# A change to a kernel

A Trainium2 kernel in Tile for eight cores. Each change is traced through the code before it is run; then its result is given, and at the end why.

## The inputs

From the reference program:

~~~python
kernel_name = 'mk_conv_attn_hybrid_d2_conv_nchw256_r2_8e67aa'
~~~

The reference program's inputs, by name, type and shape, before any split over the cores:

~~~text
x: bfloat16 [2, 128, 32, 32]
L0_conv_gn_weight: bfloat16 [128]
L0_conv_gn_bias: bfloat16 [128]
L0_conv_qkv_weight: bfloat16 [384, 128]
L0_conv_out_weight: bfloat16 [128, 128]
L0_conv_out_bias: bfloat16 [128]
L1_attn_Wk: bfloat16 [128, 128]
L1_attn_bk: bfloat16 [128]
L1_attn_Wq: bfloat16 [128, 128]
L1_attn_bq: bfloat16 [128]
L1_attn_Wv: bfloat16 [128, 128]
L1_attn_bv: bfloat16 [128]
L1_attn_Wr: bfloat16 [128, 128]
L1_attn_br: bfloat16 [128]
L1_ffn_Wr: bfloat16 [128, 8]
L1_ffn_br: bfloat16 [8]
L1_ffn_ln_g: bfloat16 [8, 128]
L1_ffn_ln_b: bfloat16 [8, 128]
L1_ffn_W1: bfloat16 [8, 128, 512]
L1_ffn_b1: bfloat16 [8, 512]
L1_ffn_W2: bfloat16 [8, 512, 128]
L1_ffn_b2: bfloat16 [8, 128]
~~~

## The kernel

This version passes the check below.

~~~python
import math
import ml_dtypes
import numpy as np
import concourse.bass as bass
from concourse import mybir
AF = mybir.ActivationFunctionType
ALU = mybir.AluOpType
AX = mybir.AxisListType
BF = mybir.dt.bfloat16
F32 = mybir.dt.float32
I32 = mybir.dt.int32
RG = [list(range(8))]
EPS = 1e-5
SAFE = 1e30
HALF_BITS = int(np.float32(0.5).view(np.int32))
def input_shard_spec():
    return {}
def kernel(tc, ins, outs):
    nc = tc.nc
    out = outs[0]
    PE, ACT, DVE, POOL, SP = (mybir.EngineType.PE, mybir.EngineType.Activation, mybir.EngineType.DVE,
                              mybir.EngineType.Pool, mybir.EngineType.SP)
    eye = np.eye(128, dtype=np.float32)
    hmask = np.kron(np.eye(8), np.ones((16, 16))).astype(np.float32)
    one0 = np.zeros((128, 128), np.float32)
    one0[0, :] = 1.0
    cb = np.concatenate([eye, np.ones((128, 128), np.float32), one0, hmask], axis=1)
    cbf_d = nc.inline_tensor(cb.astype(ml_dtypes.bfloat16), name="cbf")
    gmask = np.kron(np.eye(16), np.full((8, 8), 1.0 / 8192)).astype(np.float32)
    hm4 = np.kron(np.eye(4), np.ones((32, 1))).astype(np.float32)
    cfm = np.concatenate([gmask, hm4, hm4 / math.sqrt(128.0), np.full((128, 2), -0.5, np.float32), np.full((128, 1), EPS, np.float32),
                          np.full((128, 5), 1.0, np.float32)], axis=1)
    cf_d = nc.inline_tensor(cfm, name="cf32")
    with (
        tc.sbuf_pool(name="const", bufs=1) as cp,
        tc.sbuf_pool(name="work", bufs=2) as wp,
        tc.psum_pool(name="psT", bufs=4) as psT,
        tc.psum_pool(name="psM", bufs=4) as psM,
        tc.manual_schedule(engines={PE, ACT, DVE, POOL}),
    ):
        def mm_tile(shape, dt=F32):
            return psM.tile(shape, dt, name="mm", tag="mm")
        def bank(shape):
            return psT.tile(shape, F32, name="t", tag="t")
        def nosync(a, b):
            tc.add_manual_dep(a.ins, b.ins.name,
                              mybir.DependencyInfo(mybir.DependencyClass.NoSync, mybir.DependencyReason.DATA),
                              reason="engine order")
        x_sb = [cp.tile([128, 1024], BF, name=f"x{b}") for b in range(2)]
        xv = ins["x"][:].rearrange("b c h w -> b c (h w)")
        cbf = cp.tile([128, 512], BF, name="cbf_sb")
        qkvw = cp.tile([32, 4, 3, 128], BF, name="qkvw")
        rows = cp.tile([32, 128], BF, name="rows")
        rows2 = cp.tile([32, 128], BF, name="rows2")
        row0 = cp.tile([128, 2, 128], BF, name="row0")
        cf = cp.tile([128, 144], F32, name="cf_sb")
        wsm = cp.tile([128, 5, 128], BF, name="wsm")
        w1_sb = cp.tile([128, 8, 512], BF, name="w1_sb")
        w2_sb = cp.tile([128, 8, 512], BF, name="w2_sb")
        xo = cp.tile([128, 2, 128], BF, name="xo")
        b1_sb = cp.tile([128, 512], BF, name="b1_sb")
        wr_sb = cp.tile([128, 8], BF, name="wr_sb")
        fbr = cp.tile([128, 8], BF, name="fbr")
        b2_sb = cp.tile([8, 128], BF, name="b2_sb")
        ez = [cp.tile([128, 4, 2, 48], BF, name=f"ez{b}") for b in range(2)]
        va = [cp.tile([128, 8, 17], BF, name=f"va{b}") for b in range(2)]
        identf = cp.tile([128, 128], F32, name="identf")
        wrf = cp.tile([128, 8], F32, name="wrf")
        V = [cp.tile([128, 8, 4, 33], BF, name=f"v{b}") for b in range(2)]
        ident, onesb, one0b = cbf[:, 0:128], cbf[:, 128:256], cbf[:, 256:384]
        hmask3 = cbf[:, 384:512].rearrange("p (h v) -> p h v", h=8)
        gmaskf, mhalf, epst = cf[:, 0:128], cf[:, 136:138], cf[:, 138:139]
        onesf = cf[:, 139:140]
        nc.sync.dma_start(out=x_sb[0][:], in_=xv[0])
        nc.scalar.dma_start(out=cbf[:, 0:128], in_=cbf_d[:, 0:128])
        nc.scalar.dma_start(out=qkvw[:], in_=ins["L0_conv_qkv_weight"][:].rearrange("(n t d) c -> d n t c", n=4, t=3))
        nc.scalar.preload_act_table_set("natural_log_exp_and_others")
        zz = cp.tile([128, 640], BF, name="zz")
        nc.vector.memset(zz[:], 0.0)
        def spin(n):
            w = bank([128, 512])
            for _ in range(n):
                nc.tensor.matmul(w[:], lhsT=zz[:, 0:128], rhs=zz[:, 128:640], start=True, stop=True)
        nc.vector.memset(rows[:], 0.0)
        nc.vector.memset(rows2[:], 0.0)
        nc.vector.memset(row0[:], 0.0)
        nc.vector.memset(b1_sb[:], 0.0)
        nc.sync.dma_start(out=cf[:], in_=cf_d[:])
        for i, n in enumerate(["L0_conv_gn_weight", "L0_conv_gn_bias"]):
            nc.sync.dma_start(out=rows[i : i + 1, :], in_=ins[n][:].unsqueeze(0))
        nc.sync.dma_start(out=x_sb[1][:], in_=xv[1])
        nc.sync.dma_start(out=cbf[:, 128:512], in_=cbf_d[:, 128:512])
        for i, n in enumerate(["L0_conv_out_weight", "L1_attn_Wk", "L1_attn_Wq", "L1_attn_Wv", "L1_attn_Wr"]):
            nc.sync.dma_start(out=wsm[:, i, :], in_=ins[n][:])
        nc.sync.dma_start(out=rows2[8:16, :], in_=ins["L1_ffn_ln_g"][:])
        nc.sync.dma_start(out=rows2[16:24, :], in_=ins["L1_ffn_ln_b"][:])
        nc.sync.dma_start(out=wr_sb[:], in_=ins["L1_ffn_Wr"][:])
        nc.sync.dma_start(out=fbr[:], in_=ins["L1_ffn_br"][:].unsqueeze(0).broadcast_to([128, 8]))
        nc.sync.dma_start(out=b2_sb[:], in_=ins["L1_ffn_b2"][:])
        nc.sync.dma_start(out=b1_sb[0:8, :], in_=ins["L1_ffn_b1"][:])
        for hf in range(2):
            nc.sync.dma_start(out=w1_sb[:, 4 * hf : 4 * hf + 4, :],
                              in_=ins["L1_ffn_W1"][4 * hf : 4 * hf + 4].rearrange("e d h -> d e h"))
        for hf in range(2):
            nc.sync.dma_start(out=w2_sb[:, 4 * hf : 4 * hf + 4, :].rearrange("p e (hc d) -> p e hc d", hc=4),
                              in_=ins["L1_ffn_W2"][4 * hf : 4 * hf + 4].rearrange("e (p hc) d -> p e hc d", hc=4))
        pid = nc.gpsimd.partition_id()
        for i, n in enumerate(["L1_attn_br", "L1_attn_bv"]):
            nc.gpsimd.dma_start(out=rows2[i : i + 1, :], in_=ins[n][:].unsqueeze(0))
        nc.gpsimd.dma_start(out=row0[0:1, 0, :], in_=ins["L0_conv_out_bias"][:].unsqueeze(0))
        nc.gpsimd.dma_start(out=row0[0:1, 1, :], in_=ins["L1_attn_bq"][:].unsqueeze(0))
        def own(b):
            nc.gpsimd.tensor_copy(
                out=xo[:, b, :].unsqueeze(2),
                in_=x_sb[b][:].rearrange("p (d j) -> p d j", j=8)[:, :, bass.ds(pid, 1)])
        own(0)
        def pool_fill():
            own(1)
            for b in range(2):
                nc.gpsimd.memset(V[b][:, :, :, 32:33], 1.0)
            nc.gpsimd.tensor_copy(out=identf[:], in_=ident)
        def pool_fill2():
            for b in range(2):
                nc.gpsimd.memset(ez[b][:], 0.0)
                nc.gpsimd.memset(va[b][:, :, 16:17], 1.0)
        def pool_late():
            nc.gpsimd.tensor_copy(out=wrf[:], in_=wr_sb[:])
        G = cp.tile([128, 4, 128], BF, name="G")
        wvT = cp.tile([128, 128], BF, name="wvT")
        cols = cp.tile([128, 32], F32, name="cols")
        gbb = cp.tile([128, 1], BF, name="gbb")
        beta = cp.tile([128, 5], F32, name="beta")
        INV = 1.0 / math.sqrt(128.0)
        def s_w1():
            pt = mm_tile([128, 32], BF)
            nc.tensor.transpose(pt[:], rows[:], ident[0:32, 0:32])
            nc.vector.tensor_copy(out=cols[:], in_=pt[:])
            yield
            pgm = mm_tile([128, 4, 128])
            for h in range(4):
                nc.tensor.matmul(pgm[:, h, :], lhsT=qkvw[:, h, 0, :], rhs=qkvw[:, h, 1, :], start=True, stop=True)
            pt = mm_tile([128, 4, 32], BF)
            for h in range(4):
                nc.tensor.transpose(pt[:, h, :], qkvw[:, h, 2, :], ident[0:32, 0:32])
            nc.scalar.activation(out=G[:], in_=pgm[:], func=AF.Copy, scale=INV)
            pv = pt
            nc.vector.tensor_copy(out=gbb[:], in_=cols[:, 1:2])
            nc.vector.tensor_copy(out=wvT[:], in_=pv[:].rearrange("c h d -> c (h d)"))
            yield
            pt = mm_tile([128, 5])
            nc.tensor.matmul(pt[:, 0:1], lhsT=wvT[:], rhs=gbb[:], start=True, stop=True)
            for h in range(4):
                nc.tensor.matmul(pt[:, 1 + h : 2 + h], lhsT=G[:, h, :], rhs=gbb[:], start=True, stop=True)
            yield
            nc.vector.tensor_copy(out=beta[:], in_=pt[:])
            yield
        QK, XN, ON, T1, PKQ, ALLP, QT, R2, PAY = ([None, None] for _ in range(9))
        bad = cp.tile([128, 2], F32, name="bad")
        zr = [cp.tile([128, 4], F32, name=f"zr{b}") for b in range(2)]
        PT = [cp.tile([128, 8, 4, 128], BF, name=f"pT{b}") for b in range(2)]
        JUNK = cp.tile([128, 2, 1024], BF, name="junk")
        def s_gn(b):
            mv = wp.tile([128, 2], F32, name="gmv")
            gs = wp.tile([128, 6], F32, name="gs")
            nc.scalar.activation(out=JUNK[:, 0, :], in_=x_sb[b][:], func=AF.Square, accum_out=mv[:, 1:2])
            if b == 1:
                yield
            nc.vector.tensor_scalar(out=JUNK[:, 1, :], in0=x_sb[b][:], scalar1=1.0, scalar2=0.0, op0=ALU.mult, op1=ALU.add,
                                    accum_out=mv[:, 0:1])
            yield
            pg = mm_tile([128, 2])
            nc.tensor.matmul(pg[:], lhsT=gmaskf, rhs=mv[:], start=True, stop=True)
            yield
            nc.vector.tensor_copy(out=gs[:, 0:2], in_=pg[:])
            nc.vector.scalar_tensor_tensor(out=gs[:, 2:3], in0=gs[:, 0:1], scalar=gs[:, 0:1], in1=gs[:, 1:2],
                                           op0=ALU.mult, op1=ALU.subtract)
            xno = wp.tile([128, 128], BF, name="xno")
            xn = wp.tile([128, 1024], BF, name="xn")
            qk = wp.tile([128, 4, 128], BF, name="qk")
            QK[b], XN[b] = qk, xn
            half = [(xn[:, 512 * i : 512 * i + 512], x_sb[b][:, 512 * i : 512 * i + 512]) for i in range(2)]
            if b == 0:
                nc.scalar.activation(out=gs[:, 3:4], in_=gs[:, 2:3], func=AF.Ln, scale=-1.0, bias=epst)
                nc.scalar.activation(out=gs[:, 3:4], in_=gs[:, 3:4], func=AF.Exp, scale=-0.5)
            else:
                nc.gpsimd.tensor_scalar(out=gs[:, 3:4], in0=gs[:, 2:3], scalar1=-1.0, scalar2=EPS, op0=ALU.mult, op1=ALU.add)
                nc.gpsimd.tensor_tensor(out=gs[:, 3:4], in0=gs[:, 3:4], in1=mhalf[:, 0:1], op=ALU.pow)
            yield
            nc.vector.tensor_scalar(out=gs[:, 3:4], in0=gs[:, 3:4], scalar1=cols[:, 0:1], scalar2=None, op0=ALU.mult)
            nc.vector.tensor_scalar(out=xno[:], in0=xo[:, b, :], scalar1=gs[:, 0:1], scalar2=gs[:, 3:4], op0=ALU.subtract, op1=ALU.mult)
            nc.vector.tensor_scalar(out=half[0][0], in0=half[0][1], scalar1=gs[:, 0:1], scalar2=gs[:, 3:4],
                                    op0=ALU.subtract, op1=ALU.mult)
            yield
            ps = [mm_tile([128, 1, 128]), mm_tile([128, 3, 128])]
            for h in range(4):
                nc.tensor.matmul(ps[min(h, 1)][:, max(h - 1, 0), :], lhsT=G[:, h, :], rhs=xno[:], start=True, stop=True)
            for i in range(2):
                if b == 0 and i == 0:
                    nc.scalar.activation(out=qk[:, 0, :], in_=ps[0][:, 0, :], func=AF.Identity, bias=beta[:, 1:2])
                elif i == 0:
                    nc.vector.tensor_scalar(out=qk[:, 0, :], in0=ps[0][:, 0, :], scalar1=beta[:, 1:2], scalar2=None, op0=ALU.add)
                else:
                    nc.vector.tensor_tensor(out=qk[:, 1:4, :], in0=ps[1][:],
                                            in1=beta[:, 2:5].unsqueeze(2).broadcast_to([128, 3, 128]), op=ALU.add)
            yield
            nc.vector.tensor_scalar(out=half[1][0], in0=half[1][1], scalar1=gs[:, 0:1], scalar2=gs[:, 3:4],
                                    op0=ALU.subtract, op1=ALU.mult)
            yield
        def s_v(b):
            xn, v = XN[b], V[b]
            for i in range(2):
                pv = mm_tile([128, 4, 128])
                for t in range(4):
                    kt = 4 * i + t
                    nc.tensor.matmul(pv[:, t, :], lhsT=xn[:, 128 * kt : 128 * kt + 128], rhs=wvT[:],
                                     start=True, stop=True)
                yield
                nc.vector.tensor_copy(out=v[:, 4 * i : 4 * i + 4, :, 0:32], in_=pv[:].rearrange("p t (h d) -> p t h d", h=4))
                yield
        def s_t(b):
            xn, qk = XN[b], QK[b]
            for kt in range(8):
                t = bank([128, 4, 128])
                nc.tensor.matmul(t[:], lhsT=xn[:, 128 * kt : 128 * kt + 128], rhs=qk[:], start=True, stop=True)
                nc.scalar.activation(out=PT[b][:, kt, :, :], in_=t[:], func=AF.Exp)
                yield
        def pv_mm(po, pt_sb, v, kts):
            for kt in kts:
                for h in range(4):
                    nc.tensor.matmul(po[:, h, :], lhsT=pt_sb[:, kt, h, :], rhs=v[:, kt, h, :],
                                     start=(kt == 0 and h == 0), stop=(kt == 7 and h == 3))
        def normalise(po, on, check=None):
            rc = wp.tile([128, 4], F32, name="rc")
            nc.vector.reciprocal(rc[:].unsqueeze(2), po[:, :, 32:33])
            nc.vector.tensor_tensor(out=on[:], in0=po[:, :, 0:32], in1=rc[:].unsqueeze(2).broadcast_to([128, 4, 32]), op=ALU.mult)
            if check is not None:
                nc.vector.tensor_tensor(out=check[:].unsqueeze(2), in0=po[:, :, 32:33], in1=rc[:].unsqueeze(2), op=ALU.max)
        def s_pv(b):
            po = mm_tile([128, 4, 33])
            for i in range(2):
                pv_mm(po, PT[b], V[b], range(4 * i, 4 * i + 4))
                yield
            on = wp.tile([128, 4, 32], BF, name="on")
            normalise(po, on, zr[b])
            PAY[b] = wp.tile([128, 18], F32, name="pay")
            nc.vector.tensor_reduce(out=PAY[b][:, 17:18], in_=zr[b][:], axis=AX.X, op=ALU.max)
            ON[b] = on
            yield
        def attn_safe(b, on, sx):
            xn, v, qk = XN[b], V[b], QK[b]
            mpad = wp.tile([128, 4, 32], F32, name="mpad", bufs=1)
            nc.vector.memset(mpad[:], 0.0)
            mh = wp.tile([128, 4, 2], F32, name="mh", bufs=1)
            for h in range(4):
                for i in range(2):
                    nc.tensor.matmul(sx[:], lhsT=qk[:, h, :], rhs=xn[:, 512 * i : 512 * i + 512],
                                     start=True, stop=True)
                    nc.vector.tensor_reduce(out=mh[:, h, i : i + 1], in_=sx[:], axis=AX.X, op=ALU.max, negate=True)
            nc.vector.tensor_tensor(out=mpad[:, :, 0:1], in0=mh[:, :, 0:1], in1=mh[:, :, 1:2], op=ALU.min)
            nc.tensor.transpose(sx[:, 0:128], mpad[:].rearrange("p h i -> p (h i)"), identf[:])
            mT = wp.tile([128, 128], BF, name="mT", bufs=1)
            nc.vector.tensor_copy(out=mT[:], in_=sx[:, 0:128])
            pt_sb = wp.tile([128, 8, 4, 128], BF, name="pT2", bufs=1)
            t = sx[:].rearrange("p (j q) -> p j q", j=4)
            for h in range(4):
                for i in range(2):
                    nc.tensor.matmul(t, lhsT=onesb[32 * h : 32 * h + 1, :],
                                     rhs=mT[32 * h : 32 * h + 1, :].unsqueeze(1).broadcast_to([1, 4, 128]),
                                     start=True, stop=False)
                    for j in range(4):
                        kt = 4 * i + j
                        nc.tensor.matmul(t[:, j, :], lhsT=xn[:, 128 * kt : 128 * kt + 128], rhs=qk[:, h, :], start=False, stop=(j == 3))
                    nc.scalar.activation(out=pt_sb[:, 4 * i : 4 * i + 4, h, :], in_=t, func=AF.Exp)
            po = sx[:, 0:132].rearrange("p (h d) -> p h d", h=4)
            pv_mm(po, pt_sb, v, range(8))
            normalise(po, on)
        wsmT = cp.tile([128, 5, 128], BF, name="wsmT")
        cols2 = cp.tile([128, 32], F32, name="cols2")
        bvb = cp.tile([128, 1], BF, name="bvb")
        dconst = cp.tile([128, 1], F32, name="dconst")
        gd = cp.tile([128, 8], F32, name="gd")
        M = cp.tile([128, 8, 128], BF, name="M")
        wt = cp.tile([128, 8, 512], BF, name="wt")
        woT, wkT, wrT = wsmT[:, 0, :], wsmT[:, 1, :], wsmT[:, 4, :]
        wqvT = wsmT[:, 2:4, :]
        def s_w2():
            pt = mm_tile([128, 5, 128], BF)
            for t in range(5):
                nc.tensor.transpose(pt[:, t, :], wsm[:, t, :], ident)
            yield
            nc.vector.tensor_copy(out=wsmT[:], in_=pt[:])
            yield
            pt = mm_tile([128, 32], BF)
            nc.tensor.transpose(pt[:], rows2[:], ident[0:32, 0:32])
            nc.vector.tensor_copy(out=cols2[:], in_=pt[:])
            nc.vector.tensor_copy(out=bvb[:], in_=cols2[:, 1:2])
            nc.gpsimd.tensor_tensor(out=gd[:], in0=cols2[:, 16:24], in1=cols2[:, 8:16], op=ALU.subtract)
            nc.gpsimd.tensor_scalar(out=gd[:], in0=gd[:], scalar1=1.0 / 128, scalar2=1.0, op0=ALU.mult, op1=ALU.mult)
            yield
            pt = mm_tile([128, 1])
            nc.tensor.matmul(pt[:], lhsT=wrT, rhs=bvb[:], start=True, stop=True)
            nc.vector.tensor_add(out=dconst[:], in0=pt[:], in1=cols2[:, 0:1])
            yield
        def s_m():
            nc.gpsimd.tensor_scalar(out=b1_sb[0:8, :], in0=b1_sb[0:8, :], scalar1=1.0 / 128, scalar2=1.0, op0=ALU.mult, op1=ALU.mult)
            for e in range(8):
                nc.gpsimd.tensor_scalar(out=M[:, e, :], in0=ident, scalar1=cols2[:, 8 + e : 9 + e], scalar2=gd[:, e : e + 1],
                                        op0=ALU.mult, op1=ALU.add)
                yield
        def s_wf():
            for e in range(8):
                pw = bank([128, 512])
                nc.tensor.matmul(pw[:], lhsT=ident[:, e : e + 1].broadcast_to([128, 128]), rhs=b1_sb[:], start=True, stop=False)
                nc.tensor.matmul(pw[:], lhsT=M[:, e, :], rhs=w1_sb[:, e, :], start=False, stop=True)
                nc.scalar.activation(out=wt[:, e, :], in_=pw[:], func=AF.Copy)
                yield
        def s_chain(b, safe=False):
            pot = mm_tile([128, 128], BF)
            nc.tensor.transpose(pot[:], ON[b][:].rearrange("p h d -> p (h d)"), ident)
            p1 = mm_tile([128, 128])
            nc.tensor.matmul(p1[:], lhsT=xo[:, b, :], rhs=ident, start=True, stop=False)
            nc.tensor.matmul(p1[:], lhsT=one0b, rhs=row0[:, 0, :], start=False, stop=False)
            oT = wp.tile([128, 128], BF, name="oT")
            nc.vector.tensor_scalar(out=oT[:], in0=pot[:], scalar1=beta[:, 0:1], scalar2=None, op0=ALU.add)
            yield
            nc.tensor.matmul(p1[:], lhsT=oT[:], rhs=woT, start=False, stop=True)
            st = wp.tile([128, 6], F32, name="st1")
            nc.vector.bn_stats(st[:], p1[:])
            mv = wp.tile([128, 2], F32, name="mv1")
            nc.vector.bn_aggr(mv[:], st[:])
            rs = wp.tile([128, 1], F32, name="rs1")
            t1 = wp.tile([128, 128], F32, name="t1")
            T1[b] = t1
            if b == 1:
                nc.scalar.activation(out=rs[:], in_=mv[:, 1:2], func=AF.Ln, bias=epst)
                nc.scalar.activation(out=rs[:], in_=rs[:], func=AF.Exp, scale=-0.5)
            else:
                nc.vector.tensor_scalar(out=rs[:], in0=mv[:, 1:2], scalar1=EPS, scalar2=None, op0=ALU.add)
                nc.gpsimd.tensor_tensor(out=rs[:], in0=rs[:], in1=mhalf[:, 0:1], op=ALU.pow)
            yield
            tn = wp.tile([128, 128], BF, name="tn")
            nc.vector.tensor_scalar(out=tn[:], in0=p1[:], scalar1=mv[:, 0:1], scalar2=rs[:, 0:1], op0=ALU.subtract, op1=ALU.mult)
            pay = wp.tile([128, 18], F32, name="pay") if safe else PAY[b]
            yield
            pk = mm_tile([128, 128])
            nc.tensor.matmul(pk[:], lhsT=tn[:], rhs=wkT, start=True, stop=not safe)
            pqv = mm_tile([128, 2, 128])
            nc.tensor.matmul(pqv[:], lhsT=tn[:], rhs=wqvT, start=True, stop=False)
            nc.tensor.matmul(pqv[:, 0, :], lhsT=one0b, rhs=row0[:, 1, :], start=False, stop=True)
            PKQ[b] = pqv
            if safe:
                pkT = mm_tile([128, 128])
                nc.tensor.matmul(pkT[:], lhsT=wkT, rhs=tn[:], start=True, stop=True)
                nm = wp.tile([128, 1], BF, name="nm")
                nc.vector.tensor_reduce(out=nm[:], in_=pkT[:], axis=AX.X, op=ALU.max, negate=True)
                dg = wp.tile([128, 128], BF, name="dg")
                nc.vector.tensor_scalar(out=dg[:], in0=ident, scalar1=nm[:, 0:1], scalar2=None, op0=ALU.mult)
                nc.tensor.matmul(pk[:], lhsT=onesb, rhs=dg[:], start=False, stop=True)
                nc.vector.tensor_copy(out=pay[:, 17:18], in_=nm[:])
            nc.scalar.activation(out=ez[b][:, :, :, 0:16], in_=pk[:].rearrange("p (q s i) -> p q s i", q=4, s=2), func=AF.Exp)
            nc.scalar.activation(out=va[b][:, :, 0:16], in_=pqv[:, 1, :].rearrange("p (h v) -> p h v", h=8), func=AF.Copy)
            yield
            ezf = ez[b][:].rearrange("p q s i -> p (q s i)")
            pc = mm_tile([128, 17])
            for s in range(2):
                for qd in range(4):
                    nc.tensor.matmul(pc[32 * qd : 32 * qd + 32, :], lhsT=ezf[:, 96 * qd + 32 * s : 96 * qd + 32 * s + 32],
                                     rhs=va[b][:, 2 * qd + s, :], start=(s == 0), stop=(s == 1))
            nc.vector.tensor_copy(out=pay[:, 0:17], in_=pc[:])
            ALLP[b] = xchg(pay)
            yield
            nc.vector.tensor_scalar(out=t1[:], in0=p1[:], scalar1=dconst[:, 0:1], scalar2=None, op0=ALU.add)
            yield
        def xchg(pay):
            allp = wp.tile([128, 8, 18], F32, name="allp")
            with tc.collective(replica_groups=RG, shared_outs=[allp[:]], sems=1) as cc:
                (recv,) = cc.sems
                cc.remote_dma_broadcast_einops(allp[:], pay[:], remote_sem=recv, repeat="R p f -> S p R f")
                cc.wait_inc(recv, 16, acquire=[allp[:]])
            return allp
        def s_q(b):
            qm = wp.tile([128, 8], F32, name="qm")
            q3 = PKQ[b][:, 0, :].rearrange("p (h c) -> p h c", h=8)
            nc.vector.tensor_reduce(out=qm[:].unsqueeze(2), in_=q3, axis=AX.X, op=ALU.max)
            qe = wp.tile([128, 8, 16], F32, name="qe")
            nc.vector.tensor_tensor(out=qe[:], in0=q3, in1=qm[:].unsqueeze(2).broadcast_to([128, 8, 16]), op=ALU.subtract)
            nc.scalar.activation(out=qe[:], in_=qe[:], func=AF.Exp)
            yield
            qs = wp.tile([128, 8], F32, name="qs")
            nc.vector.tensor_reduce(out=qs[:].unsqueeze(2), in_=qe[:], axis=AX.X, op=ALU.add)
            nc.vector.reciprocal(qs[:], qs[:])
            qn = wp.tile([128, 8, 16], BF, name="qn")
            nc.vector.tensor_tensor(out=qn[:], in0=qe[:], in1=qs[:].unsqueeze(2).broadcast_to([128, 8, 16]), op=ALU.mult)
            yield
            pqt = mm_tile([128, 128], BF)
            nc.tensor.transpose(pqt[:], qn[:].rearrange("p h c -> p (h c)"), ident)
            qT = wp.tile([128, 128], BF, name="qT")
            nc.vector.tensor_copy(out=qT[:], in_=pqt[:])
            QT[b] = qT
            yield
        def s_b(b, safe=False):
            allp, t1 = ALLP[b], T1[b]
            cs = wp.tile([128, 18], F32, name="cs")
            if safe:
                nM = wp.tile([128, 1], F32, name="nM")
                nc.vector.tensor_reduce(out=nM[:], in_=allp[:, :, 17], axis=AX.X, op=ALU.min)
                w = wp.tile([128, 8], F32, name="w")
                nc.vector.tensor_scalar(out=w[:], in0=allp[:, :, 17], scalar1=-1.0, scalar2=nM[:, 0:1], op0=ALU.mult, op1=ALU.add)
                nc.scalar.activation(out=w[:], in_=w[:], func=AF.Exp)
                cw = wp.tile([128, 8, 17], F32, name="cw")
                nc.vector.tensor_tensor(out=cw[:], in0=allp[:, :, 0:17], in1=w[:].unsqueeze(2).broadcast_to([128, 8, 17]), op=ALU.mult)
                nc.vector.tensor_reduce(out=cs[:, 0:17].unsqueeze(2), in_=cw[:].rearrange("p s v -> p v s"), axis=AX.X, op=ALU.add)
            else:
                nc.vector.tensor_reduce(out=cs[:].unsqueeze(2), in_=allp[:].rearrange("p s v -> p v s"), axis=AX.X, op=ALU.add)
            yield
            rz = wp.tile([128, 1], F32, name="rz")
            nc.vector.reciprocal(rz[:], cs[:, 16:17])
            cblk = wp.tile([128, 8, 16], BF, name="cblk")
            nc.vector.scalar_tensor_tensor(out=cblk[:], in0=cs[:, 0:16].unsqueeze(1).broadcast_to([128, 8, 16]), scalar=rz[:, 0:1],
                                           in1=hmask3, op0=ALU.mult, op1=ALU.mult)
            if not safe:
                nc.gpsimd.tensor_tensor(out=bad[:, b : b + 1], in0=cs[:, 16:17], in1=rz[:], op=ALU.add)
                nc.gpsimd.tensor_tensor(out=bad[:, b : b + 1], in0=bad[:, b : b + 1], in1=cs[:, 17:18], op=ALU.add)
            yield
            pa = mm_tile([128, 128])
            nc.tensor.matmul(pa[:], lhsT=cblk[:].rearrange("p h v -> p (h v)"), rhs=QT[b][:], start=True, stop=True)
            a_sb = wp.tile([128, 128], BF, name="a_sb")
            nc.vector.tensor_copy(out=a_sb[:], in_=pa[:])
            yield
            po2 = mm_tile([128, 128])
            nc.tensor.matmul(po2[:], lhsT=wrT, rhs=a_sb[:], start=True, stop=True)
            t2 = wp.tile([128, 128], F32, name="t2")
            nc.vector.tensor_add(out=t2[:], in0=po2[:], in1=t1[:])
            yield
            st = wp.tile([128, 6], F32, name="st2")
            nc.vector.bn_stats(st[:], t2[:])
            mv = wp.tile([128, 2], F32, name="mv2")
            nc.vector.bn_aggr(mv[:], st[:])
            yield
            ve = wp.tile([128, 2], F32, name="ve2")
            nc.vector.tensor_scalar(out=ve[:, 0:1], in0=mv[:, 1:2], scalar1=1.0 + EPS, scalar2=EPS * EPS, op0=ALU.mult, op1=ALU.add)
            nc.vector.tensor_scalar(out=ve[:, 1:2], in0=mv[:, 1:2], scalar1=1.0, scalar2=EPS, op0=ALU.mult, op1=ALU.add)
            sc = wp.tile([128, 2], F32, name="sc2")
            nc.gpsimd.tensor_tensor(out=sc[:, 0:1], in0=ve[:, 0:1], in1=mhalf[:, 0:1], op=ALU.pow)
            nc.gpsimd.tensor_tensor(out=sc[:, 1:2], in0=ve[:, 1:2], in1=mhalf[:, 0:1], op=ALU.pow)
            yield
            xf = wp.tile([128, 128], BF, name="xf")
            nc.vector.tensor_scalar(out=xf[:], in0=t2[:], scalar1=mv[:, 0:1], scalar2=sc[:, 0:1], op0=ALU.subtract, op1=ALU.mult)
            pxt = mm_tile([128, 128], BF)
            nc.tensor.transpose(pxt[:], xf[:], ident)
            u = wp.tile([128, 128], F32, name="u")
            nc.vector.tensor_scalar(out=u[:], in0=t2[:], scalar1=mv[:, 0:1], scalar2=sc[:, 1:2], op0=ALU.subtract, op1=ALU.mult)
            xT = wp.tile([128, 128], BF, name="xT")
            nc.vector.tensor_scalar(out=xT[:], in0=pxt[:], scalar1=1.0, scalar2=None, op0=ALU.add)
            R2[b] = [t2, u, xT, None, None]
            yield
        def s_r(b):
            t2, u = R2[b][:2]
            put = mm_tile([128, 128])
            nc.tensor.transpose(put[:], u[:], identf[:])
            uT = wp.tile([128, 128], F32, name="uT")
            nc.vector.tensor_copy(out=uT[:], in_=put[:])
            yield
            pl = mm_tile([128, 8])
            nc.tensor.matmul(pl[:], lhsT=uT[:], rhs=wrf[:], start=True, stop=True)
            L = wp.tile([128, 8], F32, name="L")
            nc.vector.tensor_add(out=L[:], in0=pl[:], in1=fbr[:])
            top = wp.tile([128, 8], F32, name="top")
            nc.vector.max(top[:], L[:])
            nb = wp.tile([128, 1], F32, name="nb")
            nc.vector.tensor_scalar(out=nb[:], in0=top[:, 0:1], scalar1=top[:, 1:2], scalar2=-0.5, op0=ALU.add, op1=ALU.mult)
            mk = wp.tile([128, 8], F32, name="mk")
            nc.vector.tensor_scalar(out=mk[:], in0=L[:], scalar1=top[:, 1:2], scalar2=0.5, op0=ALU.is_ge, op1=ALU.mult)
            th = wp.tile([128, 8], F32, name="th")
            nc.scalar.activation(out=th[:], in_=L[:], func=AF.Tanh, bias=nb[:, 0:1])
            yield
            g = wp.tile([128, 8], F32, name="g")
            nc.vector.scalar_tensor_tensor(out=g[:], in0=th[:], scalar=1.0, in1=mk[:], op0=ALU.add, op1=ALU.mult)
            R2[b][3] = g
            pgt = mm_tile([8, 128])
            nc.tensor.transpose(pgt[:], g[:], identf[:])
            gT = wp.tile([8, 128], BF, name="gT")
            nc.vector.tensor_copy(out=gT[:], in_=pgt[:])
            yield
            pb = mm_tile([128, 128])
            nc.tensor.matmul(pb[:], lhsT=gT[:], rhs=b2_sb[:], start=True, stop=True)
            acc = wp.tile([128, 128], F32, name="acc")
            nc.vector.tensor_add(out=acc[:], in0=pb[:], in1=t2[:])
            R2[b][4] = acc
            yield
        HB = {}
        def s_up(b):
            xT = R2[b][2]
            for e in range(8):
                ph = bank([128, 4, 128])
                for hc in range(4):
                    nc.tensor.matmul(ph[:, hc, :], lhsT=wt[:, e, :].rearrange("c (p hc) -> c hc p", hc=4)[:, hc, :], rhs=xT[:],
                                     start=True, stop=True)
                hb = wp.tile([128, 4, 128], BF, name="hb", bufs=16)
                nc.scalar.activation(out=hb[:], in_=ph[:], func=AF.Gelu)
                HB[b, e] = hb
                yield
        OB = [None, None]
        def s_dn(b):
            for e in range(8):
                g, acc = R2[b][3:5]
                py = mm_tile([128, 128])
                for hc in range(4):
                    nc.tensor.matmul(py[:], lhsT=HB[b, e][:, hc, :], rhs=w2_sb[:, e, 128 * hc : 128 * hc + 128],
                                     start=(hc == 0), stop=(hc == 3))
                if e < 7:
                    nc.vector.scalar_tensor_tensor(out=acc[:], in0=py[:], scalar=g[:, e : e + 1], in1=acc[:], op0=ALU.mult, op1=ALU.add)
                else:
                    ob = wp.tile([128, 128], BF, name="ob")
                    nc.vector.scalar_tensor_tensor(out=ob[:], in0=py[:], scalar=g[:, e : e + 1], in1=acc[:], op0=ALU.mult, op1=ALU.add)
                    OB[b] = ob
                yield
        def s_out(b):
            pf = mm_tile([128, 128], BF)
            nc.tensor.transpose(pf[:], OB[b][:], ident)
            fin = wp.tile([128, 128], BF, name="fin")
            nc.vector.tensor_copy(out=fin[:], in_=pf[:])
            allx = wp.tile([128, 8, 128], BF, name="allx")
            with tc.collective(replica_groups=RG, shared_outs=[allx[:]], sems=1) as cc:
                (recv,) = cc.sems
                cc.remote_dma_broadcast_einops(allx[:], fin[:], remote_sem=recv, repeat="R p f -> S p R f")
                cc.wait_inc(recv, 16, acquire=[allx[:]])
            yield
            fo = wp.tile([128, 128, 8], BF, name="fo")
            od = out[b].rearrange("c h w -> c (h w)")
            for i in range(2):
                o, a = fo[:, 64 * i : 64 * i + 64, :].rearrange("p d j -> p j d"), allx[:, :, 64 * i : 64 * i + 64]
                if i == 0 or b == 0:
                    nc.vector.tensor_copy(out=o, in_=a)
                else:
                    nc.scalar.activation(out=o, in_=a, func=AF.Copy)
                nc.sync.dma_start(out=od[:, 512 * i : 512 * i + 512], in_=fo[:, 64 * i : 64 * i + 64, :].rearrange("p d j -> p (d j)"))
            yield
        def s_flag():
            pf = mm_tile([1, 2])
            nc.tensor.matmul(pf[:], lhsT=onesf, rhs=bad[:], start=True, stop=True)
            fs = cp.tile([1, 2], F32, name="fs")
            nc.vector.tensor_copy(out=fs[:], in_=pf[:])
            fl = cp.tile([1, 1], F32, name="fl")
            nc.vector.tensor_scalar(out=fl[:], in0=fs[:, 0:1], scalar1=fs[:, 1:2], scalar2=SAFE, op0=ALU.add, op1=ALU.is_le)
            FLAG.append(fl)
            yield
            FLAG.append(nc.values_load(FLAG[0][:].bitcast(I32)))
            yield
        FLAG = []
        def s_safe():
            with tc.If(FLAG[1] < HALF_BITS):
                for b in range(2):
                    on = wp.tile([128, 4, 32], BF, name="on")
                    sx = mm_tile([128, 512])
                    attn_safe(b, on, sx)
                    ON[b] = on
                    for stage in (s_chain(b, True), s_q(b), s_b(b, True), s_r(b)):
                        for _ in stage:
                            pass
                    up, dn = s_up(b), s_dn(b)
                    for _ in range(8):
                        next(up), next(dn)
                    for _ in s_out(b):
                        pass
            yield
        live = {}
        def go(*names):
            for n in names:
                n, _, c = n.partition("*")
                if n not in live:
                    f, a = n.rstrip("01"), n[len(n.rstrip("01")):]
                    live[n] = globals_[f](int(a)) if a else globals_[f]()
                for _ in range(int(c or 1)):
                    next(live[n], None)
        globals_ = dict(gn=s_gn, w=s_w1, v=s_v, fl=s_flag, safe=s_safe, t=s_t, pv=s_pv, ww=s_w2, wf=s_wf, m=s_m, ch=s_chain, q=s_q, b=s_b,
                        r=s_r, up=s_up, dn=s_dn, out=s_out)
        spin(8)
        go("gn0*3")
        pool_fill()
        go("w*2", "gn1")
        spin(3)
        go("w", "gn0", "w", "gn0", "v0", "t0*2", "gn1*2", "t0*2", "gn0", "gn1")
        pool_fill2()
        go("v0*2", "ww", "t0", "t0", "gn1", "t0*2", "gn1", "ww", "pv0", "v0", "t1", "gn1", "ww", "t1", "v1", "m*4", "t1")
        go("pv0", "t1", "v1", "v1", "pv0", "t1", "ch0", "t1", "ww", "ch0", "v1", "m*4", "t1", "ch0", "t1", "pv1", "wf", "pv1", "wf", "pv1", "ch0", "ch1", "ch0", "ch1")
        go("q0", "wf", "ch0", "wf")
        pool_late()
        go("ch1", "b0", "ch1", "q0", "b0")
        go("q0", "ch1", "b0", "wf", "q1", "b0", "b1", "b0", "b1", "wf", "b0")
        nc.scalar.preload_act_table_set("gelu_and_others")
        go("q1", "b0", "q1", "up0", "ch1", "b1", "up0", "b1", "wf", "r0", "b1", "up0", "b1", "wf", "r0", "up0", "r0", "b1", "up0", "r0", "up0", "dn0", "r1", "up0", "dn0", "r1", "up0")
        go("dn0", "up1", "r1", "dn0", "up1", "r1", "dn0", "up1", "dn0", "up1", "dn0", "fl", "up1", "dn0", "up1", "out0", "dn1", "up1", "dn1", "fl", "dn1", "up1", "dn1", "dn1", "out0", "dn1*3")
        go("out1", "out1", "safe")
        assert all(next(g, None) is None for g in live.values())
~~~

## The check

Each version is built for the chip and then run in the instruction-level simulator with its race detector on. The run must end, and the outputs must be finite and agree with the reference within bounds. A version can fail by a data race, a semaphore race, a deadlock, NaN or inf, wrong values, a read of memory that it has not written, or a refusal by the build. The simulator fills memory that was never written with NaN and refuses most reads of bytes that still belong to an earlier tile. Tile gives a tile its slot at its first write; tiles of one tag take their slots in the order in which the code first writes them, while other ready work may be reordered; a deadlock over slots is found when the kernel is built. The race detector takes semaphore waits and drains, with what follows from them, as order. Queue order serves between TensorE's matmuls and transposes, except in the row-tile case below; on another engine it does not order a compute instruction's write after an earlier compute instruction's read, whatever the distance. It also counts as data races, when nothing orders them, two engines on one PSUM bank and 32-partition quadrant, reads included; two matmuls from different row tiles of one tiling mode into one bank and quadrant; and two Pool instructions in which different Q7 cores both read or both write the same 16 partitions, the cores being counted from each operand's start partition. A wait on an engine's compute instruction covers its earlier compute instructions. Most reads of SBUF or PSUM bytes last written under another tensor's name are refused, padding included.

## Change 1, to the kernel above

~~~diff
--- before.py
+++ after.py
@@ -311,7 +311,9 @@
             for e in range(8):
                 pw = bank([128, 512])
                 nc.tensor.matmul(pw[:], lhsT=ident[:, e : e + 1].broadcast_to([128, 128]), rhs=b1_sb[:], start=True, stop=False)
+                yield
                 nc.tensor.matmul(pw[:], lhsT=M[:, e, :], rhs=w1_sb[:, e, :], start=False, stop=True)
+                yield
                 nc.scalar.activation(out=wt[:, e, :], in_=pw[:], func=AF.Copy)
                 yield
         def s_chain(b, safe=False):
@@ -449,7 +451,7 @@
             pxt = mm_tile([128, 128], BF)
             nc.tensor.transpose(pxt[:], xf[:], ident)
             u = wp.tile([128, 128], F32, name="u")
-            nc.vector.tensor_scalar(out=u[:], in0=t2[:], scalar1=mv[:, 0:1], scalar2=sc[:, 1:2], op0=ALU.subtract, op1=ALU.mult)
+            nc.gpsimd.tensor_scalar(out=u[:], in0=t2[:], scalar1=mv[:, 0:1], scalar2=sc[:, 1:2], op0=ALU.subtract, op1=ALU.mult)
             xT = wp.tile([128, 128], BF, name="xT")
             nc.vector.tensor_scalar(out=xT[:], in0=pxt[:], scalar1=1.0, scalar2=None, op0=ALU.add)
             R2[b] = [t2, u, xT, None, None]
@@ -583,13 +585,11 @@
         go("w", "gn0", "w", "gn0", "v0", "t0*2", "gn1*2", "t0*2", "gn0", "gn1")
         pool_fill2()
         go("v0*2", "ww", "t0", "t0", "gn1", "t0*2", "gn1", "ww", "pv0", "v0", "t1", "gn1", "ww", "t1", "v1", "m*4", "t1")
-        go("pv0", "t1", "v1", "v1", "pv0", "t1", "ch0", "t1", "ww", "ch0", "v1", "m*4", "t1", "ch0", "t1", "pv1", "wf", "pv1", "wf", "pv1", "ch0", "ch1", "ch0", "ch1")
-        go("q0", "wf", "ch0", "wf")
+        go("pv0", "t1", "v1", "v1", "pv0", "t1", "ch0", "t1", "ww", "ch0", "v1", "m*4", "t1", "ch0", "t1", "pv1", "wf*3", "pv1", "wf*3", "pv1", "ch0", "ch1", "ch0", "ch1")
+        go("q0", "wf*5")
         pool_late()
-        go("ch1", "b0", "ch1", "q0", "b0")
-        go("q0", "ch1", "b0", "wf", "q1", "b0", "b1", "b0", "b1", "wf", "b0")
+        go("ch1", "ch0", "b0", "ch1", "wf*3", "q0", "b0", "q0", "ch1", "b0", "wf*2", "b0", "q1", "wf*2")
         nc.scalar.preload_act_table_set("gelu_and_others")
-        go("q1", "b0", "q1", "up0", "ch1", "b1", "up0", "b1", "wf", "r0", "b1", "up0", "b1", "wf", "r0", "up0", "r0", "b1", "up0", "r0", "up0", "dn0", "r1", "up0", "dn0", "r1", "up0")
-        go("dn0", "up1", "r1", "dn0", "up1", "r1", "dn0", "up1", "dn0", "up1", "dn0", "fl", "up1", "dn0", "up1", "out0", "dn1", "up1", "dn1", "fl", "dn1", "up1", "dn1", "dn1", "out0", "dn1*3")
-        go("out1", "out1", "safe")
+        go("b0", "wf", "b0", "q1", "wf*2", "b1", "b0", "q1", "up0", "wf*2", "b1", "b1", "up0", "wf", "b1", "up0", "b1", "r0", "up0", "b1", "r0", "up0", "b1", "r0", "ch1")
+        go("up0", "r0", "dn0", "up0", "r1", "dn0", "up0", "r1", "up1", "dn0", "r1", "up1", "dn0", "r1", "up1", "dn0", "up1", "dn0", "up1", "dn0*2", "up1", "out0", "dn1*2", "up1", "dn1*2", "up1", "dn1*4", "out1", "fl", "out0", "fl", "out1", "safe")
         assert all(next(g, None) is None for g in live.values())
~~~

### Trace

1. The hunks in order.
 - `s_wf`: two extra `yield`s. Each e now takes three trips, with `pw` (tag "t", 4 PSUM banks) open between them.
 - `s_b`: `u` moves from `nc.vector` to `nc.gpsimd`. It touches `t2`, `mv`, `sc` and `u`, all in SBUF.
 - The `go` lists: `wf` calls become multiples, and the places of `ch0`, `ch1`, `b0`, `b1`, `q1`, `r0`, `up*`, `dn*`, `out*` and `fl` change. They touch the "mm" and "t" tags and the order in which tiles are written and read.

2. `s_wf` trips. Eight experts at three yields make 24. The calls run `wf*3`, `wf*3` (6), `wf*5` (11), `wf*3` (14), `wf*2` (16), `wf*2` (18). In the next list come `wf` (19), `wf*2` (21), `wf*2` (23) and `wf` (24). The final assert gets `None` from the exhausted body.
 Is `wt[:, e, :]` written before `s_up` reads it? `up0` trip 1 (e=0) comes after wf trip 21, so experts 0 to 6 are evacuated. Trip 2 (e=1) follows wf 23, and trip 3 follows wf 24. Expert 7 is written at 24, long before `up0` trip 8. This closes on the list itself.

3. Can the open `pw` starve the "t" tag? The `t1` stages all precede the first `wf` call. In the 21 to 24 range one `pw` is open while `up0` takes one `ph`, evacuated in the same trip by Gelu. At most two of four banks are unfinished in code order, and no later bank has to be written before an earlier one can be released. The middle of an accumulation is also undisturbed: other matmuls with `start=True` between the two `pw` matmuls go to other banks, and the Trainium skill's PSUM page limits a zero region to the output's own 2 KiB bank.

4. `M` and `b1_sb`. Both `m*4` calls precede the first `wf`, and the `b1_sb` scaling is in the first `m` trip. `w1_sb` is loaded by DMA at the top. Writers come before readers.

5. `u` on GpSimd. `in0=t2[:]` and `out=u[:]` are SBUF F32, and the pointer scalars `mv[:, 0:1]` and `sc[:, 1:2]` are SBUF F32 `[128,1]`. No PSUM operand appears, so the rule that GpSimd has no PSUM path is kept. `sc` is written by GpSimd on the same partitions, each core reading its own 16. The next reader, the `put` transpose in `s_r`, is on another engine and gets a Tile semaphore. This is legal.

6. `s_chain` has six trips: 1 ends after `oT`, 2 after `rs`, 3 after `pay`, 4 after `va`, 5 after `xchg`, and 6 after
 `nc.vector.tensor_scalar(out=t1[:], in0=p1[:], scalar1=dconst[:, 0:1], ...)`.
 `T1[b] = t1` is set in trip 2, but that is only the Python handle. The sole write of the `t1` tile is in trip 6.

7. ch0 in the new lists: trips 1 to 5 lie in the long list, and trip 6 is `"ch0"` directly before the first `"b0"`. `b0` trip 4, which reads `t1`, is later. For batch 0 the write precedes the read.

8. ch1 in the new lists: two calls end the long list (trips 1, 2). The list after `pool_late` has `"ch1"` first (3), then after `"b0"` (4), then after the third `"q0"` (5). The only other `"ch1"` is the last name of the list after the gelu preload, which is trip 6.

9. b1: its trips are 1 after `cs`, 2 after `cblk`, 3 after `a_sb`, and 4 containing
 `nc.vector.tensor_add(out=t2[:], in0=po2[:], in1=t1[:])`.
 In the list `"b1", "b0", "q1", "up0", "wf*2", "b1", "b1", "up0", "wf", "b1", "up0", "b1", ..., "b1", "r0", "ch1"` there are seven b1 trips, all before `"ch1"`. So `b1` trip 4 reads `T1[1]` before ch1 trip 6 has written it.
 Did the earlier list have this? There, `"up0", "ch1", "b1"` put ch1 trip 6 after b1 trips 1 and 2 and before trip 4. The order is therefore new.

10. Could anything make those bytes valid? `t1 = wp.tile([128, 128], F32, name="t1")` with `bufs=2` gives batch 0 and batch 1 separate slots. No memset touches the name. The safe branch's `t1` tiles come later. Dependencies follow code order, so Tile makes the late trip-6 write wait for the read (WAR) and never the reverse. VectorE is under the manual schedule as well, so the add stays ahead of the write. The `tensor_add` thus reads a tile with no write at all.

11. How it shows. The tile has no written data, and by the slot rule no slot from a first write. The read is either refused as unwritten or returns the simulator's NaN fill, from which `t2`, `mv`, `xf` and the rest of batch 1 would become NaN. A builder that demands a written slot would stop at build time, but the printed lines do not show that choice.

12. Remaining places. "mm" slots: `p1` of batch 1 is held from ch1 trip 1 to trip 6. At ch0 trip 5, `p1` of both batches, `pqv` of batch 0 and `pc` make four; `pc` is released by its copy, `pqv` by q0 trip 1 and `p1` of batch 0 by ch0 trip 6, so nothing waits in a ring. Afterwards at most `p1`, `pk` and `pqv` of batch 1 plus one short tile are live, and q1 trip 1 frees `pqv`.
 `r0` trip 4 precedes `dn0` trip 1, and r1's four trips precede `dn1`. `up0` has 5+3 trips, and `up1` 6 before `dn1` starts, then 7 and 8 ahead of the `dn1` trips needing them. `fl` runs twice before `safe`, after both `bad` columns are written.

13. Weighing. The one fault is the read of `T1[1]` in b1 trip 4 ahead of its only write in ch1 trip 6. It is certain on every schedule, because code order sets the dependence. The forecast is a read of memory never written, with a build refusal, a slot deadlock at build or NaN as the lesser possibilities for the same fault.

Verdict before the run: it reads memory that it has not written, or goes out of bounds (chance of passing: 3 in 100).

### Result

The version read memory that it had not written, or went out of bounds.

~~~text
concourse.bass_interp.WorkerFailure: Worker process crashed during simulation: 1 (exit code 1), 2 (exit code 1), 4 (exit code 1), 5 (exit code 1), 6 (exit code 1), 7 (exit code 1), 8 (exit code 1)
Worker 1 raised RuntimeError: Attempt to read data for sbuf tensor t1_520 (id: 76) accessed memory that's uninitialized
(The other workers' errors are in this exception's `raised`, and on stderr.)
~~~

## Trying a fix

Steps 9 and 10 found this: the uninitialized sbuf tensor t1_520 (id 76) that Worker 1 names is likely `T1[1]`, read by the fourth "b1" ahead of the sixth "ch1". That name must precede it; the place just before keeps the write late.

~~~diff
--- before.py
+++ after.py
@@ -591,5 +591,5 @@
         go("ch1", "ch0", "b0", "ch1", "wf*3", "q0", "b0", "q0", "ch1", "b0", "wf*2", "b0", "q1", "wf*2")
         nc.scalar.preload_act_table_set("gelu_and_others")
-        go("b0", "wf", "b0", "q1", "wf*2", "b1", "b0", "q1", "up0", "wf*2", "b1", "b1", "up0", "wf", "b1", "up0", "b1", "r0", "up0", "b1", "r0", "up0", "b1", "r0", "ch1")
+        go("b0", "wf", "b0", "q1", "wf*2", "b1", "b0", "q1", "up0", "wf*2", "b1", "b1", "up0", "wf", "ch1", "b1", "up0", "b1", "r0", "up0", "b1", "r0", "up0", "b1", "r0")
         go("up0", "r0", "dn0", "up0", "r1", "dn0", "up0", "r1", "up1", "dn0", "r1", "up1", "dn0", "r1", "up1", "dn0", "up1", "dn0", "up1", "dn0*2", "up1", "out0", "dn1*2", "up1", "dn1*2", "up1", "dn1*4", "out1", "fl", "out0", "fl", "out1", "safe")
         assert all(next(g, None) is None for g in live.values())
~~~

The sixth "ch1" now writes `t1` before the fourth "b1" adds it to `po2`, while `p1` and `dconst` are already complete. No tile is added, and `p1` of batch 1 leaves its "mm" slot sooner. The name "ch1" still occurs six times. A fault hidden until now could sit in the reordered output collectives or in `u` on GpSimd; the recount of trips, slots and readers shows none, so a pass is likely. Chance of passing: 91 in 100.

The patched version passed the check.

The pass confirms that the program builds and that the patched list leaves no refused read in the simulator; the patched version was not run on a chip. The patch cures the fault and adds no more order than the read needs. It gives up only the place of the sixth "ch1" after all "b1" trips. Any place between the fifth "ch1" and the fourth "b1" would also put the write first.

## Why change 1 failed

The rule is that most reads of a tile may stand only after a write of their bytes in code order; it comes from the code and the check. In the starting kernel `"up0", "ch1", "b1"` kept it, with the sixth "ch1" between the second and third "b1". On a chip the result would be wrong (not run): the add would take leftover SBUF bytes, and the projected sum plus `dconst` would never reach batch 1's `t2`.

The trace in hindsight. Steps 6, 8, 9 and 10 decided it, by setting the place of the last "ch1" against the fourth of seven "b1" trips. The result settles step 11's open doubt between a refused read, NaN and a build stop: the program built and the simulator refused the read. The patched version keeps the `wf` counts, the GpSimd `u` and the rest of the `go` lists, so what steps 2 to 5 and 12 closed produced no failure in the simulator.

To carry over. When a hand-ordered list of generator stages is rearranged, count each stage's trips and check that the trip that writes a shared tile, not the one that creates its handle, comes before the trip that reads it.
